# A change to a kernel

A Trainium2 kernel in raw Bass. Each change is traced through the code before it is run; then its result is given, and at the end why.

## The inputs

The reference program's inputs, by name, type and shape:

~~~text
x: float32 [16, 128, 256]
ctx_1024: float32 [16, 128, 128]
fside_BxSx2_0: float32 [16, 128, 2]
L0_xattn_Wq: float32 [256, 256]
L0_xattn_Wkv: float32 [128, 512]
L0_xattn_Wout: float32 [256, 256]
L0_xattn_bout: float32 [256]
L0_ffn_gate_w: float32 [32, 256]
L0_ffn_w_gate_up: float32 [32, 256, 352]
L0_ffn_w_down: float32 [32, 176, 256]
L0_ffn_ws_gate_up: float32 [256, 704]
L0_ffn_ws_down: float32 [352, 256]
~~~

## The kernel

This version passes the check below. Parts that the changes do not touch are left out, as marked.

~~~python
from contextlib import ExitStack
import numpy as np
import concourse.bass as bass
from concourse import mybir
ALU = mybir.AluOpType
ACT = mybir.ActivationFunctionType
AX = mybir.AxisListType
F32 = mybir.dt.float32
F16 = mybir.dt.float16
U32 = mybir.dt.uint32
P = 128
NB, D, DC = 16, 256, 128
NH, HD = 32, 8
QUADS, SLOT = NH // 4, 32
DK = D // P
MAXROW = 3 * HD
HALF = SLOT // 2
SCALE = float(1.0 / np.sqrt(np.float32(HD)))
EPS = 1e-5
TWO_PI = 6.283185
BIG = 12582912.0
NE, INNER, TOPK, CAP = 32, 176, 6, 48
GROUPS, TOPG = 8, 3
SHARED = 2 * INNER
ROUTE_SCALE = 16.0
WUP = 64.0
RESIDENT = 10
IH = INNER // 2
T = NB * P
NPAIR, LANE = NE // 2, 64
FIND = 8
class Batch:
    def __init__(self, half, par):
        self.half, self.par = half + par // 2, par % 2
        self.n = 2 * self.half + self.par
    def __add__(self, k):
        return Batch(self.half, self.par + k) if k >= 0 or self.par + k >= 0 else Batch(self.half - 1, self.par + k + 2)
def at_least(eng, sem, count):
    if not isinstance(count, int) or count > 0:
        eng.wait_ge(sem, count)
def build(nc, x, ctx_in, pos, wq, wkv, wout, bout, gate_w, w_gu, w_dn, ws_gu, ws_dn, out):
    with ExitStack() as es:
        def keep(name, shape, dt=F32):
            return es.enter_context(nc.sbuf_tensor(name, shape, dt))
        def sem(name):
            return es.enter_context(nc.semaphore(name))
        X = keep("X", [P, NB, D])
        identf = keep("identf", [P, P])
        st2 = keep("st2", [P, NB, 6])
        ring = Ring(nc, keep, sem, w_gu, w_dn)
# ... lines 51 to 54 left out
    def __init__(self, nc, keep, sem, w_gu, w_dn):
        gu = keep("ring_gu", [P, RESIDENT, 2, DK, 2 * INNER])
        dn = keep("ring_dn", [IH, RESIDENT, 2, 2, D])
        self.first_gu, self.first_dn = gu, dn
        self.gu, self.dn = ([t[:, n] for n in range(RESIDENT)] for t in (gu, dn))
        self.first_in = sem("first_in")
        self.pair_in = [sem(f"pair_in{n}") for n in range(RESIDENT)]
        self.sem = sem
        self.w_gu = w_gu.rearrange("e (c p) f -> p e c f", p=P)
        self.w_dn = w_dn.rearrange("e (p m) n -> p e m n", m=2)
        self.pairs_gu = w_gu.rearrange("(k e) (c p) f -> p k e c f", e=2, p=P)
        self.pairs_dn = w_dn.rearrange("(k e) (p m) n -> p k e m n", e=2, m=2)
    def more(self, memory):
        gu, dn = 2 * DK * 2 * INNER, 2 * 2 * D
# ... lines 69 to 76 left out
    def load(self, eng, pair):
        place = pair % len(self.gu)
        for e in range(2):
            eng.dma_start(self.gu[place][:, e], self.w_gu[:, 2 * pair + e]).then_inc(self.pair_in[place], 16)
        eng.dma_start(self.dn[place], self.w_dn[:, 2 * pair:2 * pair + 2]).then_inc(self.pair_in[place], 16)
    def wait(self, eng, pair):
        if pair < RESIDENT:
            eng.wait_ge(self.first_in, 48 * RESIDENT)
        else:
            eng.wait_ge(self.pair_in[pair % len(self.gu)], 48)
class Ahead:
    def __init__(self, nc, keep, sem, gate_w, ws_gu, ws_dn):
        self.gw = keep("gw", [NE, D])
        self.WSG = keep("WSG", [P, DK, 2, 2 * SHARED], F16)
        self.WSD = keep("WSD", [P, 3, D])
        self.zero = keep("zero", [P, D])
        self.gw_in, self.wsg_in, self.w2_in, self.zero_ok = sem("gw_in"), sem("wsg_in"), sem("w2_in"), sem("zero_ok")
        self.wsg_hi, self.wsg_lo = sem("wsg_hi"), sem("wsg_lo")
        self.sources = gate_w, ws_gu, ws_dn
    def load(self, eng, part, raw):
        gate_w, ws_gu, ws_dn = self.sources
        if part < DK:
            eng.dma_start(raw[:, part, :], ws_gu[part * P:part * P + P]).then_inc(self.wsg_in, 16)
        if part == DK:
            eng.dma_start(self.WSD[:, 0:2, :], ws_dn[0:2 * P].rearrange("(c p) n -> p c n", p=P)).then_inc(self.w2_in, 16)
        if part == DK + 1:
            eng.dma_start(self.WSD[0:SHARED - 2 * P, 2, :], ws_dn[2 * P:SHARED]).then_inc(self.w2_in, 16)
            eng.dma_start(self.gw[:, :], gate_w).then_inc(self.gw_in, 16)
    def split_hi(self, act, raw):
        act.wait_ge(self.wsg_in, 16 * DK)
        act.activation(self.WSG[:, :, 0, :], raw[:, :, :], ACT.Copy, scale=WUP).then_inc(self.wsg_hi, 1)
# ... lines 108 to 111 left out
    PARTS = DK + 2
def attention(nc, sem, X, identf, st2, ring, ahead, x, ctx_in, pos, wq, wkv, wout, bout):
    with ExitStack() as es:
        def sb(name, shape, dt=F32):
            return es.enter_context(nc.sbuf_tensor(name, shape, dt))
        POS = sb("POS", [P, NB, 2])
        WQ = sb("WQ", [P, DK, D])
        WKV = sb("WKV", [P, 2 * D])
        WO = sb("WO", [P, DK, D])
        BO = sb("BO", [P, D])
        identh = sb("identh", [P, P], F16)
        CT = [sb(f"CT{i}", [P, DC]) for i in range(2)]
# ... lines 124 to 132 left out
        V = [sb(f"V{i}", [P, NH * SLOT + SLOT]) for i in range(2)]
# ... lines 134 to 137 left out
        OT = sb("OT", [P, 4, P])
# ... lines 139 to 148 left out
        RC = sb("RC", [P, NB, 4, 2])
        RS = sb("RS", [P, NB, 4, 2])
        bank = [es.enter_context(nc.psum_tensor(f"bank{i}", [P, 512], F32)) for i in range(8)]
# ... lines 152 to 180 left out
        def inside(b, lo=0, hi=NB - 1):
            return not isinstance(b.n, int) or lo <= b.n <= hi
# ... lines 183 to 202 left out
        def _(sp):
            sp.dma_start(POS[:, :, :], pos.rearrange("b p a -> p b a")).then_inc(pos_in, 16)
            for c in range(4):
                sp.dma_start(X[:, 4 * c:4 * c + 4, :], xr[:, 4 * c:4 * c + 4, :]).then_inc(x_in[c], 16)
                if c == 0:
                    sp.dma_start(CT[0][:, :], ctx_in[0]).then_inc(ctx_in_s[0], 16)
                    sp.dma_start(WQ[:, :, :], wq.rearrange("(c p) n -> p c n", p=P)).then_inc(w_in, 16)
                    sp.dma_start(WKV[:, :], wkv).then_inc(w_in, 16)
                    sp.dma_start(WO[:, :, :], wout.rearrange("(c p) n -> p c n", p=P)).then_inc(w_in, 16)
                    sp.dma_start(BO[:, :], bout.rearrange("(a n) -> a n", a=1).broadcast_to([P, D])).then_inc(bo_in, 16)
            def period(b):
                m1, m4 = b + 1, b + 4
                if inside(m1):
                    if isinstance(b.n, int) and b.n < 1:
                        sp.wait_ge(kz_zero, 2)
                        sp.wait_ge(kT_ok, m1.n + 1)
                    else:
                        sp.wait_ge(exp_ok, QUADS * b.n)
                    for j in range(4):
                        sp.dma_start(kz[m1.par][32 * j:32 * j + 32, j, :, :],
                                     kT[32 * j:32 * j + 32, :, :]).then_inc(kz_in[m1.par], 16)
                for g in (1, 3, 5, 7):
                    who, half = (b, (g + 3) // 2) if g < 5 else (m1, (g - 5) // 2)
                    if inside(who):
                        k = 4 * who.n + half
                        sp.wait_ge(mxs_ok, k + 1)
                        sp.dma_start(qst[who.par][MAXROW:P:SLOT, 2 * half:2 * half + 2, :],
                                     mxs[half % 2][:, :]).then_inc(mr_in[half % 2], 16)
                    if g == 1 and inside(m4):
                        at_least(sp, xcT_mm, m4.n - 1)
                        sp.wait_ge(consts, 2)
                        sp.dma_start(CT[m4.par][:, :], ctx_in[m4.n]).then_inc(ctx_in_s[m4.par], 16)
            periods(sp, period)
        @block.gpsimd
        def _(pool):
            pool.memset(identf[:, :], 0.0).then_inc(consts, 1)
            pool.memset(identh[:, :], 0.0).then_inc(consts, 1)
            pool.wait_ge(consts, 2)
            for m in (identf, identh):
                pool.affine_select(out=m[:, :], in_=m[:, :], compare_op=ALU.not_equal, fill=1.0, base=0,
                                   pattern=[[-1, P]], channel_multiplier=1).then_inc(consts2, 1)
            for i in range(2):
                pool.memset(tokst[i][:, :, :, MAXROW:SLOT], 0.0).then_inc(consts2, 1)
            pool.wait_ge(consts2, 4)
            for i in range(2):
                pool.memset(tokst[i][:, 1, :, MAXROW:MAXROW + 1], 1.0).then_inc(consts2, 1)
            for i in range(2):
                pool.memset(V[i][:, :], 0.0).then_inc(consts, 1)
            pool.wait_ge(consts, 4)
            for i in range(2):
                pool.memset(Vh[i][:, :, :, HD], 1.0).then_inc(consts, 1)
            pool.memset(ahead.zero[:, :], 0.0).then_inc(ahead.zero_ok, 1)
            def add_bias(m):
                at_least(pool, xn_ok, m.n + 1)
                pool.tensor_tensor(X[:, m.n, :], X[:, m.n, :], BO[:, :], ALU.add).then_inc(x_biased, 1)
            pool.wait_ge(bo_in, 16)
            def period(b):
                if inside(b + 3):
                    add_bias(b + 3)
                    if isinstance(b.n, int) and b.n == -3:
                        for i in range(2):
                            pool.memset(kz[i][:, :, :, :].rearrange("p j q t -> p (j q t)").bitcast(F32), 0.0).then_inc(kz_zero, 1)
                    if not (isinstance(b.n, int) and b.n == -3):
                        split(pool, b + 3)
            periods(pool, period)
# ... lines 268 to 271 left out
            def std(a, e, k):
                act.wait_ge(mv1_ok, 2 * k + 2)
                act.activation(rs1[:, a:e, 0], nb1[:, a:e, 0], ACT.Sqrt).then_inc(std1, 1)
# ... lines 275 to 444 left out
            def project_k(m):
                at_least(pe, xcT_ok, m.n + 1)
                pe.matmul(M1[:, D:2 * D], xcT[m.par][:, DK, :], WKV[:, 0:D], start=True, stop=True)
# ... lines 448 to 463 left out
            def project_v(m):
                at_least(pe, x1_ok, m.n - 2)
                pe.matmul(M0[:, 0:D], xcT[m.par][:, DK, :], WKV[:, D:2 * D], start=True, stop=True).then_inc(v_mm, 1)
# ... lines 467 to 474 left out
            def transpose_max(m, half):
                pe.wait_ge(max_ok, QUADS * m.n + 2 * half + 2)
                pe.transpose(SB[1][:, 0:P // 2].bitcast(F16), mx[half % 2][:, :], identh[:, :]).then_inc(mxT_mm, 1)
# ... lines 478 to 551 left out
def mixture(nc, sem, X, identf, st2, ring, ahead, out):
    G4, R = 4, CAP // 4
    FC = [(0, 128), (128, 128), (256, SHARED - 256)]
    SPLIT = [(c, a, b) for c in range(DK) for a, b in ((0, 0), (0, 1), (1, 0))]
    AHEAD = 3
    HB = 6
    H_STORED = [16 * len(range(i, NB // 2, HB // 2)) for i in range(HB // 2)]
    ROW = D + NE
    with ExitStack() as es:
        def sb(name, shape, dt=F32):
            return es.enter_context(nc.sbuf_tensor(name, shape, dt))
        table = nc.dram_tensor("table", (T, ROW), F32, kind="Internal").ap()
        gw, WSG, WSD, zero, gw_in, w2_in = ahead.gw, ahead.WSG, ahead.WSD, ahead.zero, ahead.gw_in, ahead.w2_in
        odd = nc.dram_tensor("odd", (T + CAP, D), F32, kind="Internal").ap()
        hT = sb("hT", [P, 2, DK, T], F16)
        mv2 = sb("mv2", [P, NB, 2])
        rs2 = sb("rs2", [P, NB])
# ... lines 569 to 582 left out
        cum = sb("cum", [P, T + 2 * FIND], F16)
# ... lines 584 to 586 left out
        tok = sb("tok", [P, R])
        toki = sb("toki", [P, R], U32)
        own = sb("own", [P, NE])
        io64 = sb("io64", [P, 2 * LANE])
        place = sb("place", [P, R, 2 * LANE])
        tw = sb("tw", [P, R, 2, NE])
        xg = sb("xg", [P, R, ROW])
        chosen4 = xg[:, :, :].rearrange("p r d -> p (r d)")[:, 0:NB * G4 * NE // 2].bitcast(F16).rearrange("p (b g e) -> p b g e", b=NB, g=G4)
        xbT = sb("xbT", [P, DK, NE * CAP + LANE - CAP])
        sc = xbT[:, 0, 0:NB * NE].rearrange("p (b e) -> p b e", b=NB)
        eq = [xbT[:, 0, (2 + i) * NB * NE // 2:(3 + i) * NB * NE // 2].bitcast(F16).rearrange("p (b e) -> p b e", b=NB) for i in range(3)]
        gm, gif, *kp = (xbT[:, 1, i * NB * 8:(i + 1) * NB * 8].rearrange("p (b g) -> p b g", b=NB) for i in range(2 + TOPG))
        pcol = sb("pcol", [CAP, 1])
        twp = sb("twp", [P, 2, NE])
        wpair = sb("wpair", [P, NPAIR])
        inv = sb("inv", [CAP, NE])
        dst = sb("dst", [CAP, NE], U32)
        sg = [sb(f"sg{i}", [P, 512]) for i in range(2)]
        ac = [sb(f"ac{i}", [P, 3, 512]) for i in range(2)]
        ro = [sb(f"ro{i}", [P, D]) for i in range(2)]
        h = ac[1][:, :, :].rearrange("p f t -> p (f t)").rearrange("p (b d) -> p b d", d=D)
        acf = [ac[i][:, :, :].rearrange("p f t -> p (f t)") for i in range(2)]
        es_ = [acf[i][:, 0:INNER].rearrange("p (m q) -> p m q", m=2) for i in range(2)]
        ea = [acf[i][:, INNER:2 * INNER].rearrange("p (m q) -> p m q", m=2) for i in range(2)]
        eaT = [acf[i][0:IH, 2 * INNER:2 * INNER + 2 * P].rearrange("p (m q) -> p m q", m=2) for i in range(2)]
        ys = [acf[i // 2][:, 640 + D * (i % 2):640 + D * (i % 2) + D] for i in range(3)]
        bank = [es.enter_context(nc.psum_tensor(f"mbank{i}", [P, 512], F32)) for i in range(8)]
        GU, TB, LG = bank[0:4], bank[5:7], bank[7]
        DN = bank[4], bank[7]
        XB = bank[5], bank[0], bank[6], bank[1]
        EB, YB, ET = bank[0:3], bank[3:5], bank[5:7]
        mc_ok, mc2_ok = sem("mc_ok"), sem("mc2_ok")
        mv2_ok, std2, rs2_ok = sem("mv2_ok"), sem("std2"), sem("rs2_ok")
        hT_hi = sem("hT_hi")
        h_ok, h_in, hT_mm, hT_ok = sem("h_ok"), [sem(f"h_in{i}") for i in range(HB // 2)], sem("hT_mm"), sem("hT_ok")
        gwT_mm, gwT_hi, gwT_ok, lgT_mm, lgT_ok, lg_mm = (sem(n) for n in ("gwT_mm", "gwT_hi", "gwT_ok", "lgT_mm", "lgT_ok", "lg_mm"))
        route, sc_ok, ex_ok, wt_ok, wt_in = sem("route"), sem("sc_ok"), sem("ex_ok"), sem("wt_ok"), sem("wt_in")
        chosen_ok, cum_mm, cum_ok = sem("chosen_ok"), sem("cum_mm"), sem("cum_ok")
        ranks_ok, found_ok, toki_ok, xg_in = sem("ranks_ok"), sem("found_ok"), sem("toki_ok"), [sem(f"xg_in{r}") for r in range(R)]
        tw_ok, tw_mm, tw48_ok, dst_ok = sem("tw_ok"), sem("tw_mm"), sem("tw48_ok"), sem("dst_ok")
        xb_mm, xb_ok = sem("xb_mm"), [sem("xb_ok_even"), sem("xb_ok_odd")]
        up_mm, sg_ok, ac_ok, dn_mm, ro_ok = sem("up_mm"), sem("sg_ok"), sem("ac_ok"), sem("dn_mm"), sem("ro_ok")
        zero_in = sem("zero_in")
        ac3_ok = sem("ac3_ok")
        dn_ok, ro_in = sem("dn_ok"), sem("ro_in")
        eup_mm, es_ok, ea_ok, eaT_mm, eaT_ok, y_mm, ys_ok = (sem(n) for n in ("eup_mm", "es_ok", "ea_ok", "eaT_mm", "eaT_ok", "y_mm", "ys_ok"))
        sum_in = sem("sum_in")
        add_in = [sem("add_in_even"), sem("add_in_odd")]
        def product(c):
            return (ac_ok, c + 1) if c < 9 else (ac3_ok, c - 8)
        def tiles(k, half=None):
            a = 4 * k + (2 * half if half else 0)
            return range(a, a + (4 if half is None else 2))
        def place_rows(eng, copy, r):
            eng.wait_ge(xb_mm, r + 1)
            for c in range(DK):
                ins = copy(xbT[:, c, 0:NE * CAP].rearrange("p (e g r) -> p r g e", e=NE, g=G4)[:, r],
                           XB[r % 4][:, c * P:c * P + P].rearrange("p (g e) -> p g e", g=G4))
            ins.then_inc(xb_ok[r % 2], 1)
# ... lines 646 to 649 left out
        def _(sp):
            for j in range(NB // 2):
                sp.wait_ge(h_ok, 2 * j + 2)
                i = j % (HB // 2)
                sp.dma_start(table[2 * j * P:2 * j * P + 2 * P, 0:D].rearrange("(b p) d -> p b d", p=P),
                             h[:, 2 * i:2 * i + 2, :]).then_inc(h_in[i], 16)
            sp.wait_ge(ahead.zero_ok, 1)
            sp.dma_start(out[T:T + CAP, :], zero[0:CAP, :]).then_inc(zero_in, 16)
            sp.dma_start(odd[T:T + CAP, :], zero[0:CAP, :]).then_inc(zero_in, 16)
            sp.dma_start(odd[0:T, :].rearrange("(b p) d -> p b d", p=P), zero[:, :].unsqueeze(1).broadcast_to([P, NB, D])).then_inc(zero_in, 16)
            sp.wait_ge(wt_ok, 1)
            sp.dma_start(table[:, D:ROW].rearrange("(b p) e -> p b e", p=P), wt[:, :, :]).then_inc(wt_in, 16)
            for k in range(4):
                if k == 3:
                    sp.wait_ge(up_mm, 12)
                    ring.load(sp, RESIDENT)
                sp.wait_ge(ro_ok, 4 * k + 4)
                sp.dma_start(out[512 * k:512 * k + 512, :].rearrange("(b p) d -> p b d", p=P), X[:, 4 * k:4 * k + 4, :]).then_inc(ro_in, 16)
            sp.wait_ge(ro_in, 16 * 4)
            ring.load(sp, RESIDENT + 1)
            for k in range(RESIDENT + 2, NPAIR):
                sp.wait_ge(y_mm, k - RESIDENT - 1)
                ring.load(sp, k)
        @block.gpsimd
        def _(pool):
            pool.memset(tri[:, :], 1.0).then_inc(mc_ok, 1)
            pool.memset(carry[:, :], 0.0).then_inc(mc2_ok, 1)
            pool.wait_ge(mc_ok, 1)
            pool.affine_select(out=tri[:, 0:P], in_=tri[:, 0:P], compare_op=ALU.is_ge, fill=0.0, base=0,
                               pattern=[[1, P]], channel_multiplier=-1).then_inc(mc2_ok, 1)
            pool.iota(io8[:, :], [[1, GROUPS]], base=0, channel_multiplier=0, allow_small_or_imprecise_dtypes=True).then_inc(mc2_ok, 1)
            pool.iota(io32[:, :], [[1, NE]], base=0, channel_multiplier=0, allow_small_or_imprecise_dtypes=True).then_inc(mc2_ok, 1)
            pool.iota(io64[:, :], [[0, 2], [1, LANE]], base=0, channel_multiplier=0, allow_small_or_imprecise_dtypes=True).then_inc(mc2_ok, 1)
            pool.memset(xbT[:, :, NE * CAP:], 0.0).then_inc(mc2_ok, 1)
            pool.iota(pcol[:, :], [[0, 1]], base=0, channel_multiplier=1, allow_small_or_imprecise_dtypes=True).then_inc(mc2_ok, 1)
            for g in range(G4):
                rows = slice(NE * g, NE * g + NE)
                pool.wait_ge(mc2_ok, 7 + 2 * g)
                at_least(pool, ranks_ok, 2 * g)
                pool.iota(thr[rows, :], [[1, R]], base=R * g, channel_multiplier=0, allow_small_or_imprecise_dtypes=True).then_inc(mc2_ok, 1)
                pool.iota(own[rows, :], [[1, NE]], base=0, channel_multiplier=-1, allow_small_or_imprecise_dtypes=True).then_inc(mc2_ok, 1)
                for to in (ranks[rows, :], cum[rows, T:]):
# ... lines 692 to 696 left out
            def residual(k, half=None):
                for m in tiles(k, half):
                    pool.wait_ge(dn_ok, m + 1)
                    pool.tensor_tensor(X[:, m, :], X[:, m, :], ro[m % 2][:, :], ALU.add).then_inc(ro_ok, 1)
            def gather(i):
                for r in range(3 * i, 3 * i + 3):
                    pool.wait_ge(toki_ok, 1 + r // FIND)
                    pool.indirect_dma_start(xg[:, r, :], None, table[:, :], bass.IndirectOffsetOnAxis(ap=toki[:, r:r + 1], axis=0)
                                            ).then_inc(xg_in[r], 16)
# ... lines 706 to 723 left out
            gather(3)
            residual(2)
            residual(3)
            pool.wait_ge(zero_in, 48)
            pool.wait_ge(ro_in, 16 * 4)
            for k in range(NPAIR):
                for w, to in ((0, out), (1, odd)):
                    rows = slice(LANE * w, LANE * w + CAP)
                    pool.wait_ge(ys_ok, k + 1)
                    at_least(pool, add_in[w], 16 * k)
                    pool.indirect_dma_start(to[:, :], bass.IndirectOffsetOnAxis(ap=dst[:, 2 * k + w:2 * k + w + 1], axis=0),
                                            ys[k % 3][rows, :], None, compute_op=ALU.add).then_inc(add_in[w], 16)
            for w in range(2):
                pool.wait_ge(add_in[w], 16 * NPAIR)
            pool.dma_start(out[0:T, :], odd[0:T, :], accum_op=ALU.add, max_dma_last_dim=8192).then_inc(sum_in, 16)
            pool.wait_ge(sum_in, 16)
        @block.scalar
        def _(act):
            act.wait_ge(mv2_ok, 2)
# ... lines 743 to 751 left out
            def hi(m):
                act.wait_ge(hT_mm, m + 1)
                act.copy(hT[:, 0, :, m * P:m * P + P], TB[m % 2][:, 0:D].rearrange("p (c t) -> p c t", c=DK)).then_inc(hT_hi, 1)
# ... lines 755 to 759 left out
            def gate(k, f):
                c, n = 3 * k + f, FC[f][1]
                act.wait_ge(up_mm, c + 1)
                if c > 1:
                    act.wait_ge(*product(c - 2))
                act.activation(sg[c % 2][0:n, :], GU[2 * (c % 2)][0:n, :], ACT.Silu, scale=1 / WUP)
                if c == 3:
                    for i in range(HB // 2):
                        act.wait_ge(h_in[i], H_STORED[i])
                at_least(act, dn_mm, 4 * (k - 1))
                act.activation(ac[k % 2][0:n, f, :], GU[2 * (c % 2) + 1][0:n, :], ACT.Copy, scale=1 / WUP).then_inc(sg_ok, 1)
            def shared_rows(k, half=None):
                for m in tiles(k, half):
                    act.wait_ge(dn_mm, m + 1)
                    at_least(act, ro_ok, m - 1)
                    act.copy(ro[m % 2][:, :], DN[m % 2][:, 0:D]).then_inc(dn_ok, 1)
# ... lines 776 to 791 left out
            shared_rows(2, 0)
            gate(3, 2)
            shared_rows(2, 1)
            shared_rows(3)
            act.wait_ge(toki_ok, 2)
            for r in range(0, R, 2):
                place_rows(act, act.copy, r)
            def evac_eaT(k):
                act.wait_ge(eaT_mm, k + 1)
                at_least(act, y_mm, k - 1)
                act.copy(eaT[k % 2][:, :, :], ET[k % 2][0:IH, 0:2 * P].rearrange("p (m q) -> p m q", m=2)).then_inc(eaT_ok, 1)
            for k in range(NPAIR):
                act.wait_ge(eup_mm, k + 1)
                at_least(act, ea_ok, k - 1)
                act.activation(es_[k % 2][:, :, :], EB[k % 3][:, 0:INNER].rearrange("p (q m) -> p m q", m=2), ACT.Silu).then_inc(es_ok, 1)
                if k == 0:
                    evac_eaT(0)
                if k > 1:
                    evac_eaT(k - 1)
            evac_eaT(NPAIR - 1)
        @block.vector
        def _(dve):
            done = [0]
            def step(ins):
                done[0] += 1
                ins.then_inc(route, 1)
                dve.wait_ge(route, done[0])
# ... lines 819 to 903 left out
            for half, (a, e) in enumerate(((0, FIND), (FIND, R))):
                dve.max_index(found[:, a:a + FIND], ranks[:, a:a + FIND], cum[:, :]).then_inc(found_ok, 1)
                dve.wait_ge(found_ok, half + 1)
                dve.tensor_scalar(toki[:, a:e], found[:, a:e], float(T - 1), None, ALU.min).then_inc(toki_ok, 1)
            step(dve.tensor_scalar(tok[:, :], found[:, 0:R], float(T), None, ALU.min))
            for f in range(3):
                n = FC[f][1]
                dve.wait_ge(sg_ok, 9 + f + 1)
                dve.tensor_tensor(ac[1][0:n, f, :], ac[1][0:n, f, :], sg[(9 + f) % 2][0:n, :], ALU.mult).then_inc(ac3_ok, 1)
            own_r = own[:, :].unsqueeze(1).broadcast_to([P, R, NE])
            dve.tensor_tensor(tw[:, :, 0, :], own_r, tok[:, :].unsqueeze(2).broadcast_to([P, R, NE]), ALU.mult)
            for r in range(1, R, 2):
                place_rows(dve, dve.tensor_copy, r)
            for r in range(R):
                dve.wait_ge(xg_in[r], 16)
            dve.tensor_tensor(tw[:, :, 1, :], own_r, xg[:, :, D:ROW], ALU.mult).then_inc(tw_ok, 1)
            def places():
                dve.wait_ge(tw_mm, 1)
                step(dve.tensor_copy(twp[:, :, :], LG[:, 0:2 * NE].rearrange("p (a e) -> p a e", a=2)))
                step(dve.tensor_scalar(inv[:, :], twp[0:CAP, 0, :], float(T), pcol[:, :], ALU.is_ge, ALU.mult))
                dve.tensor_tensor(dst[:, :], inv[:, :], twp[0:CAP, 0, :], ALU.add)
                for w in range(2):
                    rows = slice(LANE * w, LANE * w + LANE)
                    step(dve.tensor_copy(wpair[rows, :], twp[rows, 1, w:NE:2]))
            def weighted(k):
                dve.wait_ge(y_mm, k + 1)
                for w in range(2):
                    at_least(dve, add_in[w], 16 * (k - 2))
                dve.tensor_scalar(ys[k % 3][:, :], YB[k % 2][:, 0:D], wpair[:, k:k + 1], None, ALU.mult).then_inc(ys_ok, 1)
            for k in range(NPAIR):
                dve.wait_ge(es_ok, k + 1)
                at_least(dve, eaT_mm, k - 1)
                dve.tensor_tensor(ea[k % 2][:, :, :], EB[k % 3][:, INNER:2 * INNER].rearrange("p (q m) -> p m q", m=2),
                                  es_[k % 2][:, :, :], ALU.mult).then_inc(ea_ok, 1)
                if k == 0:
                    places()
                    weighted(0)
                if k > 2:
                    weighted(k - 2)
            weighted(NPAIR - 2)
            weighted(NPAIR - 1)
        @block.tensor
        def _(pe):
# ... lines 947 to 977 left out
            def up(k, f):
                i, (a, n) = 3 * k + f, FC[f]
                at_least(pe, sg_ok, i - 1)
                for w in range(2):
                    for j, (c, u, v) in enumerate(SPLIT):
                        ins = pe.matmul(GU[2 * (i % 2) + w][0:n, :], WSG[:, c, u, w * SHARED + a:w * SHARED + a + n],
                                        hT[:, v, c, 512 * k:512 * k + 512], start=(j == 0), stop=(j == len(SPLIT) - 1))
                ins.then_inc(up_mm, 1)
            def down(m):
                k, j = m // 4, m % 4
                pe.wait_ge(*product(3 * k + 2))
                at_least(pe, dn_ok, m - 1)
                if m == 1:
                    pe.wait_ge(sc_ok, 1)
                for f in range(3):
                    n = FC[f][1]
                    ins = pe.matmul(DN[m % 2][:, 0:D], ac[k % 2][0:n, f, j * P:j * P + P], WSD[0:n, f, :], start=(f == 0), stop=(f == 2))
                ins.then_inc(dn_mm, 1)
            def cumulate(c):
                at_least(pe, cum_ok, c - 1)
                for i in range(4):
                    ins = pe.matmul(TB[c % 2][:, i * P:512], chosen4[:, 4 * c + i, :, :], tri[:, 0:512 - i * P], start=(i == 0), stop=(i == 3))
                ins.then_inc(cum_mm, 1)
# ... lines 1001 to 1012 left out
                down(m)
            up(2, 1)
            up(2, 2)
            up(3, 0)
            up(3, 1)
            for m in tiles(2, 0):
                down(m)
            up(3, 2)
            for m in (*tiles(2, 1), *tiles(3)):
                down(m)
            pe.wait_ge(sg_ok, 12)
            for r in range(R):
                pe.wait_ge(xg_in[r], 16)
                at_least(pe, xb_ok[r % 2], r // 2 - 1)
                for c in range(DK):
                    ins = pe.transpose(XB[r % 4][:, c * P:c * P + P], xg[:, r, c * P:c * P + P], identf[:, :])
                ins.then_inc(xb_mm, 1)
            def tokens_weights():
                pe.wait_ge(tw_ok, 1)
                pe.wait_ge(dn_ok, NB)
                for r in range(R):
                    ins = pe.matmul(LG[:, 0:2 * NE], place[:, r, :], tw[:, r, :, :], start=(r == 0), stop=(r == R - 1))
                ins.then_inc(tw_mm, 1)
            for w in range(2):
                pe.wait_ge(xb_ok[w], R // 2)
            def pair_up(k):
                place = k % len(ring.gu)
                ring.wait(pe, k)
                for c in range(DK):
                    for e in (2 * k, 2 * k + 1):
                        lane = slice(LANE * (e % 2), LANE * (e % 2) + LANE)
                        ins = pe.matmul(EB[k % 3][lane, 0:2 * INNER], xbT[:, c, e * CAP:e * CAP + LANE], ring.gu[place][:, e % 2, c, :],
                                        start=(c == 0), stop=(c == DK - 1), tile_position=(0, LANE * (e % 2)))
                ins.then_inc(eup_mm, 1)
            def pair_turn(k):
                pe.wait_ge(ea_ok, k + 1)
                at_least(pe, eaT_ok, k - 1)
                for m in range(2):
                    ins = pe.transpose(ET[k % 2][0:IH, m * P:m * P + P], ea[k % 2][:, m, :], identf[:, :])
                ins.then_inc(eaT_mm, 1)
            def pair_down(k):
                place = k % len(ring.gu)
                pe.wait_ge(eaT_ok, k + 1)
                at_least(pe, ys_ok, k - 1)
                for m in range(2):
                    for e in (2 * k, 2 * k + 1):
                        lane = slice(LANE * (e % 2), LANE * (e % 2) + LANE)
                        ins = pe.matmul(YB[k % 2][lane, 0:D], eaT[k % 2][:, m, lane], ring.dn[place][:, e % 2, m, :],
                                        start=(m == 0), stop=(m == 1), tile_position=(0, LANE * (e % 2)))
                ins.then_inc(y_mm, 1)
            for k in range(NPAIR):
                at_least(pe, ea_ok, k - 2)
                pair_up(k)
                if k == 0:
                    tokens_weights()
                    pair_turn(0)
                    pair_down(0)
                if k > 1:
                    pair_turn(k - 1)
                if k > 2:
                    pair_down(k - 2)
            pair_turn(NPAIR - 1)
            pair_down(NPAIR - 2)
            pair_down(NPAIR - 1)
_INS = ["x", "ctx_1024", "fside_BxSx2_0", "L0_xattn_Wq", "L0_xattn_Wkv", "L0_xattn_Wout", "L0_xattn_bout",
        "L0_ffn_gate_w", "L0_ffn_w_gate_up", "L0_ffn_w_down", "L0_ffn_ws_gate_up", "L0_ffn_ws_down"]
def kernel(**inputs):
    import concourse.bacc as bacc
    from concourse.bass_utils import run_bass_kernel_spmd
    nc = bacc.Bacc("TRN2", target_bir_lowering=False, num_devices=1)
    arrays, args = {}, []
    for name in _INS:
        a = np.ascontiguousarray(inputs[name])
        arrays[f"in_{name}"] = a
        args.append(nc.dram_tensor(f"in_{name}", a.shape, F32, kind="ExternalInput").ap())
    out = nc.dram_tensor("out", (T + CAP, D), F32, kind="ExternalOutput").ap()
    build(nc, *args, out)
    r = run_bass_kernel_spmd(nc, [arrays], core_ids=[0])
    return r.results[0]["out"][:T].reshape(NB, P, D)
~~~

## The check

Each version is built for the chip and then run in the instruction-level simulator with its race detector on. The run must end, and the outputs must be finite and agree with the reference within bounds. A version can fail by a data race, a semaphore race, a deadlock, NaN or inf, wrong values, a read of memory that it has not written, or a refusal by the build. The simulator fills memory that was never written with NaN and refuses most reads of bytes that still belong to an earlier tile.

## Change 1, to the kernel above

~~~diff
--- before.py
+++ after.py
@@ -28,6 +28,8 @@
 IH = INNER // 2
 T = NB * P
 NPAIR, LANE = NE // 2, 64
+GANG = 4
+USED = LANE + CAP
 FIND = 8
 class Batch:
     def __init__(self, half, par):
@@ -557,12 +559,14 @@
     HB = 6
     H_STORED = [16 * len(range(i, NB // 2, HB // 2)) for i in range(HB // 2)]
     ROW = D + NE
+    SAME = [sum(GANG - i for i in range(j)) * P for j in range(GANG + 1)]
+    YW = 5
     with ExitStack() as es:
         def sb(name, shape, dt=F32):
             return es.enter_context(nc.sbuf_tensor(name, shape, dt))
         table = nc.dram_tensor("table", (T, ROW), F32, kind="Internal").ap()
         gw, WSG, WSD, zero, gw_in, w2_in = ahead.gw, ahead.WSG, ahead.WSD, ahead.zero, ahead.gw_in, ahead.w2_in
-        odd = nc.dram_tensor("odd", (T + CAP, D), F32, kind="Internal").ap()
+        acc = nc.dram_tensor("acc", (T + GANG * P, D), F32, kind="Internal").ap()
         hT = sb("hT", [P, 2, DK, T], F16)
         mv2 = sb("mv2", [P, NB, 2])
         rs2 = sb("rs2", [P, NB])
@@ -596,11 +600,20 @@
         sc = xbT[:, 0, 0:NB * NE].rearrange("p (b e) -> p b e", b=NB)
         eq = [xbT[:, 0, (2 + i) * NB * NE // 2:(3 + i) * NB * NE // 2].bitcast(F16).rearrange("p (b e) -> p b e", b=NB) for i in range(3)]
         gm, gif, *kp = (xbT[:, 1, i * NB * 8:(i + 1) * NB * 8].rearrange("p (b g) -> p b g", b=NB) for i in range(2 + TOPG))
-        pcol = sb("pcol", [CAP, 1])
-        twp = sb("twp", [P, 2, NE])
         wpair = sb("wpair", [P, NPAIR])
-        inv = sb("inv", [CAP, NE])
-        dst = sb("dst", [CAP, NE], U32)
+        tpair = sb("tpair", [P, NPAIR])
+        spare = sb("spare", [P, NPAIR])
+        again = sb("again", [P, NPAIR])
+        moved = sb("moved", [P, NPAIR])
+        limit = sb("limit", [P, 1])
+        lift = sb("lift", [P, 1])
+        dst = sb("dst", [P, NPAIR], U32)
+        ones = sb("ones", [P, P], F16)
+        same1 = sb("same1", [P, SAME[GANG]], F16)
+        same = WSD[:, :, :].rearrange("p c n -> p (c n)").bitcast(F16)[:, 0:SAME[GANG]], same1
+        tokrow = cum[:, 0:NPAIR * P].rearrange("p (k l) -> p k l", k=NPAIR)
+        spread = xbT[:, 0, 0:NPAIR * P // 2].bitcast(F16).rearrange("p (k l) -> p k l", k=NPAIR)
+        yw = [WSG[:, :, :, :].rearrange("p c a f -> p (c a f)")[:, 2 * D * i:2 * D * i + 2 * D].rearrange("p (a n) -> p a n", a=2) for i in range(YW)]
         sg = [sb(f"sg{i}", [P, 512]) for i in range(2)]
         ac = [sb(f"ac{i}", [P, 3, 512]) for i in range(2)]
         ro = [sb(f"ro{i}", [P, D]) for i in range(2)]
@@ -609,12 +622,13 @@
         es_ = [acf[i][:, 0:INNER].rearrange("p (m q) -> p m q", m=2) for i in range(2)]
         ea = [acf[i][:, INNER:2 * INNER].rearrange("p (m q) -> p m q", m=2) for i in range(2)]
         eaT = [acf[i][0:IH, 2 * INNER:2 * INNER + 2 * P].rearrange("p (m q) -> p m q", m=2) for i in range(2)]
-        ys = [acf[i // 2][:, 640 + D * (i % 2):640 + D * (i % 2) + D] for i in range(3)]
+        ys = [acf[i // 2][:, 640 + D * (i % 2):640 + D * (i % 2) + D] for i in range(GANG)]
         bank = [es.enter_context(nc.psum_tensor(f"mbank{i}", [P, 512], F32)) for i in range(8)]
         GU, TB, LG = bank[0:4], bank[5:7], bank[7]
         DN = bank[4], bank[7]
         XB = bank[5], bank[0], bank[6], bank[1]
-        EB, YB, ET = bank[0:3], bank[3:5], bank[5:7]
+        EB, YB, ET = bank[0:2], bank[3:5], bank[5:7]
+        ZB = bank[2], bank[7]
         mc_ok, mc2_ok = sem("mc_ok"), sem("mc2_ok")
         mv2_ok, std2, rs2_ok = sem("mv2_ok"), sem("std2"), sem("rs2_ok")
         hT_hi = sem("hT_hi")
@@ -623,15 +637,17 @@
         route, sc_ok, ex_ok, wt_ok, wt_in = sem("route"), sem("sc_ok"), sem("ex_ok"), sem("wt_ok"), sem("wt_in")
         chosen_ok, cum_mm, cum_ok = sem("chosen_ok"), sem("cum_mm"), sem("cum_ok")
         ranks_ok, found_ok, toki_ok, xg_in = sem("ranks_ok"), sem("found_ok"), sem("toki_ok"), [sem(f"xg_in{r}") for r in range(R)]
-        tw_ok, tw_mm, tw48_ok, dst_ok = sem("tw_ok"), sem("tw_mm"), sem("tw48_ok"), sem("dst_ok")
+        tw_ok, tw_mm, dst_ok = sem("tw_ok"), sem("tw_mm"), sem("dst_ok")
         xb_mm, xb_ok = sem("xb_mm"), [sem("xb_ok_even"), sem("xb_ok_odd")]
         up_mm, sg_ok, ac_ok, dn_mm, ro_ok = sem("up_mm"), sem("sg_ok"), sem("ac_ok"), sem("dn_mm"), sem("ro_ok")
         zero_in = sem("zero_in")
         ac3_ok = sem("ac3_ok")
         dn_ok, ro_in = sem("dn_ok"), sem("ro_in")
         eup_mm, es_ok, ea_ok, eaT_mm, eaT_ok, y_mm, ys_ok = (sem(n) for n in ("eup_mm", "es_ok", "ea_ok", "eaT_mm", "eaT_ok", "y_mm", "ys_ok"))
-        sum_in = sem("sum_in")
-        add_in = [sem("add_in_even"), sem("add_in_odd")]
+        sum_in, yw_ok = sem("sum_in"), sem("yw_ok")
+        add_in = [sem(f"add_in{j}") for j in range(GANG)]
+        tt_ok, tt_mm, tp_ok, spread_ok, row_mm, row_ok = (sem(n) for n in ("tt_ok", "tt_mm", "tp_ok", "spread_ok", "row_mm", "row_ok"))
+        flag, same_ok, yhi_ok, z_mm, lanes_ok = sem("flag"), sem("same_ok"), sem("yhi_ok"), sem("z_mm"), sem("lanes_ok")
         def product(c):
             return (ac_ok, c + 1) if c < 9 else (ac3_ok, c - 8)
         def tiles(k, half=None):
@@ -655,8 +671,7 @@
                              h[:, 2 * i:2 * i + 2, :]).then_inc(h_in[i], 16)
             sp.wait_ge(ahead.zero_ok, 1)
             sp.dma_start(out[T:T + CAP, :], zero[0:CAP, :]).then_inc(zero_in, 16)
-            sp.dma_start(odd[T:T + CAP, :], zero[0:CAP, :]).then_inc(zero_in, 16)
-            sp.dma_start(odd[0:T, :].rearrange("(b p) d -> p b d", p=P), zero[:, :].unsqueeze(1).broadcast_to([P, NB, D])).then_inc(zero_in, 16)
+            sp.dma_start(acc[T:T + GANG * P, :].rearrange("(b p) d -> p b d", p=P), zero[:, :].unsqueeze(1).broadcast_to([P, GANG, D])).then_inc(zero_in, 16)
             sp.wait_ge(wt_ok, 1)
             sp.dma_start(table[:, D:ROW].rearrange("(b p) e -> p b e", p=P), wt[:, :, :]).then_inc(wt_in, 16)
             for k in range(4):
@@ -664,12 +679,19 @@
                     sp.wait_ge(up_mm, 12)
                     ring.load(sp, RESIDENT)
                 sp.wait_ge(ro_ok, 4 * k + 4)
-                sp.dma_start(out[512 * k:512 * k + 512, :].rearrange("(b p) d -> p b d", p=P), X[:, 4 * k:4 * k + 4, :]).then_inc(ro_in, 16)
+                sp.dma_start(acc[512 * k:512 * k + 512, :].rearrange("(b p) d -> p b d", p=P), X[:, 4 * k:4 * k + 4, :]).then_inc(ro_in, 16)
             sp.wait_ge(ro_in, 16 * 4)
             ring.load(sp, RESIDENT + 1)
             for k in range(RESIDENT + 2, NPAIR):
                 sp.wait_ge(y_mm, k - RESIDENT - 1)
                 ring.load(sp, k)
+            for j in range(GANG):
+                sp.wait_ge(add_in[j], 16 * (NPAIR // GANG))
+            for k in range(4):
+                rows = slice(T // 4 * k, T // 4 * k + T // 4)
+                sp.dma_start(out[rows, :].rearrange("(p r) d -> p (r d)", p=P), acc[rows, :].rearrange("(p r) d -> p (r d)", p=P)).then_inc(sum_in, 16)
+            sp.wait_ge(zero_in, 32)
+            sp.wait_ge(sum_in, 64)
         @block.gpsimd
         def _(pool):
             pool.memset(tri[:, :], 1.0).then_inc(mc_ok, 1)
@@ -681,7 +703,17 @@
             pool.iota(io32[:, :], [[1, NE]], base=0, channel_multiplier=0, allow_small_or_imprecise_dtypes=True).then_inc(mc2_ok, 1)
             pool.iota(io64[:, :], [[0, 2], [1, LANE]], base=0, channel_multiplier=0, allow_small_or_imprecise_dtypes=True).then_inc(mc2_ok, 1)
             pool.memset(xbT[:, :, NE * CAP:], 0.0).then_inc(mc2_ok, 1)
-            pool.iota(pcol[:, :], [[0, 1]], base=0, channel_multiplier=1, allow_small_or_imprecise_dtypes=True).then_inc(mc2_ok, 1)
+            pool.memset(ones[:, :], 1.0).then_inc(mc2_ok, 1)
+            pool.iota(spare[:, :], [[0, NPAIR // GANG], [P, GANG]], base=T, channel_multiplier=1, allow_small_or_imprecise_dtypes=True).then_inc(lanes_ok, 1)
+            for w in range(2):
+                pool.wait_ge(lanes_ok, 1 + 3 * w)
+                a = LANE * w
+                pool.memset(limit[a:a + LANE, :], 1.0 + w).then_inc(lanes_ok, 1)
+                pool.memset(lift[a:a + LANE, :], T + 2.0).then_inc(lanes_ok, 1)
+                pool.wait_ge(lanes_ok, 3 + 3 * w)
+                pool.affine_select(out=lift[a:a + LANE, :], in_=lift[a:a + LANE, :], compare_op=ALU.is_ge, fill=0.0, base=-CAP,
+                                   pattern=[[0, 1]], channel_multiplier=1).then_inc(lanes_ok, 1)
+            pool.wait_ge(lanes_ok, 7)
             for g in range(G4):
                 rows = slice(NE * g, NE * g + NE)
                 pool.wait_ge(mc2_ok, 7 + 2 * g)
@@ -724,19 +756,17 @@
             gather(3)
             residual(2)
             residual(3)
-            pool.wait_ge(zero_in, 48)
+            pool.wait_ge(zero_in, 32)
             pool.wait_ge(ro_in, 16 * 4)
+            pool.wait_ge(dst_ok, 1)
             for k in range(NPAIR):
-                for w, to in ((0, out), (1, odd)):
-                    rows = slice(LANE * w, LANE * w + CAP)
-                    pool.wait_ge(ys_ok, k + 1)
-                    at_least(pool, add_in[w], 16 * k)
-                    pool.indirect_dma_start(to[:, :], bass.IndirectOffsetOnAxis(ap=dst[:, 2 * k + w:2 * k + w + 1], axis=0),
-                                            ys[k % 3][rows, :], None, compute_op=ALU.add).then_inc(add_in[w], 16)
-            for w in range(2):
-                pool.wait_ge(add_in[w], 16 * NPAIR)
-            pool.dma_start(out[0:T, :], odd[0:T, :], accum_op=ALU.add, max_dma_last_dim=8192).then_inc(sum_in, 16)
-            pool.wait_ge(sum_in, 16)
+                j = k % GANG
+                pool.wait_ge(ys_ok, k + 1)
+                if j == 0 and k:
+                    for i in range(GANG):
+                        pool.wait_ge(add_in[i], 16 * (k // GANG))
+                pool.indirect_dma_start(acc[:, :], bass.IndirectOffsetOnAxis(ap=dst[0:USED, k:k + 1], axis=0),
+                                        ys[j][0:USED, :], None, compute_op=ALU.add).then_inc(add_in[j], 16)
         @block.scalar
         def _(act):
             act.wait_ge(mv2_ok, 2)
@@ -793,6 +823,9 @@
             gate(3, 2)
             shared_rows(2, 1)
             shared_rows(3)
+            for g in range(NPAIR // GANG):
+                act.wait_ge(row_mm, g + 1)
+                act.copy(tokrow[:, GANG * g:GANG * g + GANG, :], TB[g % 2][:, :].rearrange("p (k l) -> p k l", k=GANG)).then_inc(row_ok, 1)
             act.wait_ge(toki_ok, 2)
             for r in range(0, R, 2):
                 place_rows(act, act.copy, r)
@@ -800,15 +833,21 @@
                 act.wait_ge(eaT_mm, k + 1)
                 at_least(act, y_mm, k - 1)
                 act.copy(eaT[k % 2][:, :, :], ET[k % 2][0:IH, 0:2 * P].rearrange("p (m q) -> p m q", m=2)).then_inc(eaT_ok, 1)
+            def evac_z(k):
+                act.wait_ge(z_mm, k + 1)
+                at_least(act, add_in[k % GANG], 16 * (k // GANG))
+                act.copy(ys[k % GANG][:, :], ZB[k % 2][:, 0:D]).then_inc(ys_ok, 1)
             for k in range(NPAIR):
                 act.wait_ge(eup_mm, k + 1)
                 at_least(act, ea_ok, k - 1)
-                act.activation(es_[k % 2][:, :, :], EB[k % 3][:, 0:INNER].rearrange("p (q m) -> p m q", m=2), ACT.Silu).then_inc(es_ok, 1)
-                if k == 0:
-                    evac_eaT(0)
-                if k > 1:
+                act.activation(es_[k % 2][:, :, :], EB[k % 2][:, 0:INNER].rearrange("p (q m) -> p m q", m=2), ACT.Silu).then_inc(es_ok, 1)
+                if k > 0:
                     evac_eaT(k - 1)
+                if k > 2:
+                    evac_z(k - 3)
             evac_eaT(NPAIR - 1)
+            for k in range(NPAIR - 3, NPAIR):
+                evac_z(k)
         @block.vector
         def _(dve):
             done = [0]
@@ -906,39 +945,67 @@
                 dve.wait_ge(found_ok, half + 1)
                 dve.tensor_scalar(toki[:, a:e], found[:, a:e], float(T - 1), None, ALU.min).then_inc(toki_ok, 1)
             step(dve.tensor_scalar(tok[:, :], found[:, 0:R], float(T), None, ALU.min))
+            own_r = own[:, :].unsqueeze(1).broadcast_to([P, R, NE])
+            dve.tensor_tensor(tw[:, :, 0, :], own_r, tok[:, :].unsqueeze(2).broadcast_to([P, R, NE]), ALU.mult).then_inc(tt_ok, 1)
+            dve.wait_ge(lanes_ok, 7)
+            dve.wait_ge(tt_mm, 1)
+            for w in range(2):
+                rows = slice(LANE * w, LANE * w + LANE)
+                dve.tensor_scalar(tpair[rows, :], TB[0][rows, w:NE:2], lift[rows, :], None, ALU.add).then_inc(tp_ok, 1)
+            dve.wait_ge(tp_ok, 2)
+            dve.tensor_tensor(spread[:, :, :], identf[:, :].unsqueeze(1).broadcast_to([P, NPAIR, P]),
+                              tpair[:, :].unsqueeze(2).broadcast_to([P, NPAIR, P]), ALU.mult).then_inc(spread_ok, 1)
             for f in range(3):
                 n = FC[f][1]
                 dve.wait_ge(sg_ok, 9 + f + 1)
                 dve.tensor_tensor(ac[1][0:n, f, :], ac[1][0:n, f, :], sg[(9 + f) % 2][0:n, :], ALU.mult).then_inc(ac3_ok, 1)
-            own_r = own[:, :].unsqueeze(1).broadcast_to([P, R, NE])
-            dve.tensor_tensor(tw[:, :, 0, :], own_r, tok[:, :].unsqueeze(2).broadcast_to([P, R, NE]), ALU.mult)
+            dve.wait_ge(row_ok, NPAIR // GANG)
+            for k in range(NPAIR):
+                later = tokrow[:, k:k + GANG - k % GANG, :].rearrange("p k l -> p (k l)")[:, LANE:]
+                n = (GANG - k % GANG) * P - LANE
+                dve.tensor_scalar(sg[0][:, 0:n], later, tpair[:, k:k + 1], None, ALU.is_equal, ALU.add,
+                                  accum_out=again[:, k:k + 1]).then_inc(flag, 1)
+                dve.wait_ge(flag, k + 1)
+            dve.tensor_scalar(again[:, :], again[:, :], limit[:, :], None, ALU.is_ge).then_inc(flag, 1)
+            dve.wait_ge(flag, NPAIR + 1)
+            dve.scalar_tensor_tensor(out=again[:, :], in0=tpair[:, :], scalar=float(T), in1=again[:, :], op0=ALU.is_ge, op1=ALU.max).then_inc(flag, 1)
+            dve.tensor_tensor(moved[:, :], spare[:, :], tpair[:, :], ALU.subtract).then_inc(flag, 1)
+            dve.wait_ge(flag, NPAIR + 3)
+            dve.tensor_tensor(moved[:, :], moved[:, :], again[:, :], ALU.mult).then_inc(flag, 1)
+            dve.wait_ge(flag, NPAIR + 4)
+            dve.tensor_tensor(dst[:, :], moved[:, :], tpair[:, :], ALU.add).then_inc(dst_ok, 1)
             for r in range(1, R, 2):
                 place_rows(dve, dve.tensor_copy, r)
             for r in range(R):
                 dve.wait_ge(xg_in[r], 16)
             dve.tensor_tensor(tw[:, :, 1, :], own_r, xg[:, :, D:ROW], ALU.mult).then_inc(tw_ok, 1)
-            def places():
+            def weights():
                 dve.wait_ge(tw_mm, 1)
-                step(dve.tensor_copy(twp[:, :, :], LG[:, 0:2 * NE].rearrange("p (a e) -> p a e", a=2)))
-                step(dve.tensor_scalar(inv[:, :], twp[0:CAP, 0, :], float(T), pcol[:, :], ALU.is_ge, ALU.mult))
-                dve.tensor_tensor(dst[:, :], inv[:, :], twp[0:CAP, 0, :], ALU.add)
                 for w in range(2):
                     rows = slice(LANE * w, LANE * w + LANE)
-                    step(dve.tensor_copy(wpair[rows, :], twp[rows, 1, w:NE:2]))
+                    step(dve.tensor_copy(wpair[rows, :], ZB[1][rows, w:NE:2]))
+            def matches(k):
+                g, j = k // GANG, k % GANG
+                at_least(dve, z_mm, (g - 1) * GANG)
+                n = (GANG - j) * P
+                dve.tensor_scalar(same[g % 2][:, SAME[j]:SAME[j] + n], tokrow[:, k:k + GANG - j, :].rearrange("p k l -> p (k l)"),
+                                  tpair[:, k:k + 1], None, ALU.is_equal).then_inc(same_ok, 1)
             def weighted(k):
                 dve.wait_ge(y_mm, k + 1)
-                for w in range(2):
-                    at_least(dve, add_in[w], 16 * (k - 2))
-                dve.tensor_scalar(ys[k % 3][:, :], YB[k % 2][:, 0:D], wpair[:, k:k + 1], None, ALU.mult).then_inc(ys_ok, 1)
+                at_least(dve, z_mm, k // GANG * GANG if k % GANG == 0 else k - 1)
+                dve.tensor_scalar(yw[k % YW][:, 0, :], YB[k % 2][:, 0:D], wpair[:, k:k + 1], None, ALU.mult).then_inc(yhi_ok, 1)
+                dve.wait_ge(yhi_ok, k + 1)
+                dve.scalar_tensor_tensor(out=yw[k % YW][:, 1, :], in0=YB[k % 2][:, 0:D], scalar=wpair[:, k:k + 1], in1=yw[k % YW][:, 0, :],
+                                         op0=ALU.mult, op1=ALU.subtract).then_inc(yw_ok, 1)
             for k in range(NPAIR):
                 dve.wait_ge(es_ok, k + 1)
                 at_least(dve, eaT_mm, k - 1)
-                dve.tensor_tensor(ea[k % 2][:, :, :], EB[k % 3][:, INNER:2 * INNER].rearrange("p (q m) -> p m q", m=2),
+                dve.tensor_tensor(ea[k % 2][:, :, :], EB[k % 2][:, INNER:2 * INNER].rearrange("p (q m) -> p m q", m=2),
                                   es_[k % 2][:, :, :], ALU.mult).then_inc(ea_ok, 1)
                 if k == 0:
-                    places()
-                    weighted(0)
-                if k > 2:
+                    weights()
+                matches(k)
+                if k > 1:
                     weighted(k - 2)
             weighted(NPAIR - 2)
             weighted(NPAIR - 1)
@@ -993,6 +1060,16 @@
                     n = FC[f][1]
                     ins = pe.matmul(DN[m % 2][:, 0:D], ac[k % 2][0:n, f, j * P:j * P + P], WSD[0:n, f, :], start=(f == 0), stop=(f == 2))
                 ins.then_inc(dn_mm, 1)
+            def slot_tokens():
+                pe.wait_ge(tt_ok, 1)
+                for r in range(R):
+                    ins = pe.matmul(TB[0][:, 0:NE], place[:, r, :], tw[:, r, 0, :], start=(r == 0), stop=(r == R - 1))
+                ins.then_inc(tt_mm, 1)
+            def token_rows():
+                pe.wait_ge(spread_ok, 1)
+                for g in range(NPAIR // GANG):
+                    at_least(pe, row_ok, g - 1)
+                    pe.matmul(TB[g % 2][:, :], ones[:, :], spread[:, GANG * g:GANG * g + GANG, :], start=True, stop=True).then_inc(row_mm, 1)
             def cumulate(c):
                 at_least(pe, cum_ok, c - 1)
                 for i in range(4):
@@ -1013,25 +1090,30 @@
                 down(m)
             up(2, 1)
             up(2, 2)
+            slot_tokens()
             up(3, 0)
             up(3, 1)
             for m in tiles(2, 0):
                 down(m)
             up(3, 2)
-            for m in (*tiles(2, 1), *tiles(3)):
+            for m in tiles(2, 1):
+                down(m)
+            token_rows()
+            for m in tiles(3):
                 down(m)
             pe.wait_ge(sg_ok, 12)
+            pe.wait_ge(row_ok, NPAIR // GANG)
             for r in range(R):
                 pe.wait_ge(xg_in[r], 16)
                 at_least(pe, xb_ok[r % 2], r // 2 - 1)
                 for c in range(DK):
                     ins = pe.transpose(XB[r % 4][:, c * P:c * P + P], xg[:, r, c * P:c * P + P], identf[:, :])
                 ins.then_inc(xb_mm, 1)
-            def tokens_weights():
+            def slot_weights():
                 pe.wait_ge(tw_ok, 1)
                 pe.wait_ge(dn_ok, NB)
                 for r in range(R):
-                    ins = pe.matmul(LG[:, 0:2 * NE], place[:, r, :], tw[:, r, :, :], start=(r == 0), stop=(r == R - 1))
+                    ins = pe.matmul(ZB[1][:, 0:NE], place[:, r, :], tw[:, r, 1, :], start=(r == 0), stop=(r == R - 1))
                 ins.then_inc(tw_mm, 1)
             for w in range(2):
                 pe.wait_ge(xb_ok[w], R // 2)
@@ -1041,7 +1123,7 @@
                 for c in range(DK):
                     for e in (2 * k, 2 * k + 1):
                         lane = slice(LANE * (e % 2), LANE * (e % 2) + LANE)
-                        ins = pe.matmul(EB[k % 3][lane, 0:2 * INNER], xbT[:, c, e * CAP:e * CAP + LANE], ring.gu[place][:, e % 2, c, :],
+                        ins = pe.matmul(EB[k % 2][lane, 0:2 * INNER], xbT[:, c, e * CAP:e * CAP + LANE], ring.gu[place][:, e % 2, c, :],
                                         start=(c == 0), stop=(c == DK - 1), tile_position=(0, LANE * (e % 2)))
                 ins.then_inc(eup_mm, 1)
             def pair_turn(k):
@@ -1053,27 +1135,43 @@
             def pair_down(k):
                 place = k % len(ring.gu)
                 pe.wait_ge(eaT_ok, k + 1)
-                at_least(pe, ys_ok, k - 1)
+                at_least(pe, yw_ok, k - 1)
                 for m in range(2):
                     for e in (2 * k, 2 * k + 1):
                         lane = slice(LANE * (e % 2), LANE * (e % 2) + LANE)
                         ins = pe.matmul(YB[k % 2][lane, 0:D], eaT[k % 2][:, m, lane], ring.dn[place][:, e % 2, m, :],
                                         start=(m == 0), stop=(m == 1), tile_position=(0, LANE * (e % 2)))
                 ins.then_inc(y_mm, 1)
+            def combine(k):
+                g, j = k // GANG, k % GANG
+                pe.wait_ge(yw_ok, k + 1)
+                pe.wait_ge(same_ok, k + 1)
+                at_least(pe, ys_ok, k - 1)
+                if k == 1:
+                    pe.wait_ge(es_ok, 1)
+                for i in range(j + 1):
+                    a = SAME[i] + (j - i) * P
+                    for half in range(2):
+                        ins = pe.matmul(ZB[k % 2][:, 0:D], same[g % 2][:, a:a + P], yw[(k - j + i) % YW][:, half, :],
+                                        start=(i + half == 0), stop=(i == j and half == 1))
+                ins.then_inc(z_mm, 1)
             for k in range(NPAIR):
-                at_least(pe, ea_ok, k - 2)
+                at_least(pe, ea_ok, k - 1)
                 pair_up(k)
                 if k == 0:
-                    tokens_weights()
-                    pair_turn(0)
-                    pair_down(0)
+                    slot_weights()
+                if k > 0:
+                    pair_turn(k - 1)
                 if k > 1:
-                    pair_turn(k - 1)
+                    pair_down(k - 2)
                 if k > 2:
-                    pair_down(k - 2)
+                    combine(k - 3)
             pair_turn(NPAIR - 1)
             pair_down(NPAIR - 2)
+            combine(NPAIR - 3)
             pair_down(NPAIR - 1)
+            combine(NPAIR - 2)
+            combine(NPAIR - 1)
 _INS = ["x", "ctx_1024", "fside_BxSx2_0", "L0_xattn_Wq", "L0_xattn_Wkv", "L0_xattn_Wout", "L0_xattn_bout",
         "L0_ffn_gate_w", "L0_ffn_w_gate_up", "L0_ffn_w_down", "L0_ffn_ws_gate_up", "L0_ffn_ws_down"]
 def kernel(**inputs):
~~~

### Trace

1. The hunks in order.
 - Constants: GANG = 4, USED = 112. SAME = [0, 512, 896, 1152, 1280], YW = 5.
 - DRAM `odd` becomes `acc` with T + 512 rows.
 - SBUF: `tpair`, `spare`, `again`, `moved`, `limit`, `lift`, `dst`, `ones`, `same1` are new. Views are laid over WSD (`same[0]`), `cum` (`tokrow`), xbT (`spread`) and WSG (`yw`). `ys` has four slots.
 - PSUM: EB is banks 0-1, ZB is banks 2 and 7.
 - Semaphores: tw48_ok goes; `tt_*`, `tp_ok`, `spread_ok`, `row_mm`, `row_ok`, `flag`, `same_ok`, `yhi_ok`, `yw_ok`, `z_mm`, `lanes_ok` and four `add_in` are added.
 - sp: stores go to `acc`, and a final copy to `out` follows.
 - pool: `ones`, `spare`, `limit` and `lift` are filled, and there is one scatter per pair.
 - act: four `tokrow` copies after `shared_rows(3)`, and `evac_z`.
 - dve: token columns, duplicate flags, `dst`, `matches`, split `weighted`.
 - pe: `slot_tokens` after `up(2, 2)`, `token_rows` between `tiles(2, 1)` and `tiles(3)`, `combine`.

2. Do the views fit? `yw` needs 5 x 512 = 2560 fp16 of WSG's 2 x 2 x 704 = 2816. `same[0]` needs 1280 of WSD's 768 x 2 = 1536. `tokrow` needs 16 x 128 = 2048 of `cum`'s 2064. `spread` takes 1024 fp32 columns of xbT, as 2048 fp16. All fit. SBUF growth is a few KiB at most and the total cannot be formed from the printed lines.

3. Are the pool setup counts right? Before the `g` loop, mc2_ok collects carry, affine_select, io8, io32, io64, the xbT memset and `ones`: 7, which matches `pool.wait_ge(mc2_ok, 7 + 2 * g)` at g = 0, so replacing `pcol` by `ones` keeps the count. lanes_ok: `spare` gives 1; w = 0 waits 1, adds two, waits 3, adds one (4); w = 1 waits 4, reaches 6, waits 6, ends at 7. `pool.wait_ge(lanes_ok, 7)` and dve's same wait are met. Pool needs nothing from other engines for these.

4. Does fp16 keep the token numbers? Tokens are 0 to 2047, an empty slot holds T = 2048, and the dead lanes hold 0 + `T + 2.0` = 2050. All are exact in fp16 (even numbers from 2048 to 4096 are). Empty slots and repeats go to `spare`, at most 2048 + 128 x 3 + 127 = 2559, inside `acc`'s 2560 rows.

5. Can `slot_tokens` be reached and passed? PE waits `tt_ok` 1 after `up(2, 2)`. dve increments it right after `tok`, before the products with sg_ok 10 to 12, so on the printed lines it does not need `up(3, 0)`. dve then waits `tt_mm` 1, which PE supplies at that point. The dve lines before `max_index`, and who fills `place`, are left out. On the printed lines this handshake closes: tt_ok, tt_mm, two increments of tp_ok, then `spread_ok`.

6. PE up to `token_rows`. `up(3, 0)`, `up(3, 1)`, `up(3, 2)` wait sg_ok 8, 9, 10. `tiles(2, 0)` is range(8, 10) because half = 0 is not None, and `tiles(2, 1)` is range(10, 12). `down(10)` needs dn_ok 9 and `down(11)` needs dn_ok 10; act's `shared_rows(2, 0)` brings dn_ok to 10 before `gate(3, 2)`. `gate(3, 2)` waits `product(9)`, ac3_ok 1, from dve after `spread_ok`; dve gets sg_ok 10 from gate (3, 0). So PE completes `down(11)` with dn_mm = 12.

7. `token_rows` on PE, by hand: four trips, since NPAIR // GANG = 4, each with `at_least(pe, row_ok, g - 1)`.
 - g = 0: count -1, no wait; writes TB[0], row_mm 1.
 - g = 1: count 0, no wait; writes TB[1], row_mm 2.
 - g = 2: count 1, so PE waits row_ok >= 1.
 - g = 3: count 2.
 What increments row_ok? Only act's `act.copy(tokrow[...], TB[g % 2]...).then_inc(row_ok, 1)`; the name is new, so no left-out old line can hold another.

8. Does act reach that copy? Act's order is `gate(3, 2)`, `shared_rows(2, 1)`, `shared_rows(3)`, then the loop with `act.wait_ge(row_mm, g + 1)`. `shared_rows(2, 1)` handles m = 10, 11 and needs dn_mm 11 and 12: both present. `shared_rows(3)` starts with m = 12: `act.wait_ge(dn_mm, m + 1)`, dn_mm >= 13.

9. Who brings dn_mm to 13? `down(12)`, the first trip of `for m in tiles(3): down(m)`. On PE that loop stands after `token_rows()`. PE sits at g = 2 waiting for row_ok 1; act sits before its first copy waiting for dn_mm 13. Could another engine open either? dn_mm is incremented only in `down`, on PE, and row_ok only on act. Could PE run `down(12)` past the wait? The Trainium skill's TensorE page allows only LDWEIGHTS to be pulled ahead; MATMULs stay in program order. The cycle therefore stands, whatever the timing.

10. Does anything soften it? In the old code the same `shared_rows(3)` was fed directly: `for m in (*tiles(2, 1), *tiles(3))` had no wait on act's later work between. The new waits put act's later work in front of PE's down(12). The other engines follow: dve stops at `dve.wait_ge(row_ok, 4)`, pool at `residual(3)` for dn_ok 13, sp at ro_ok 16.

11. Remaining places, briefly. Act's tokrow writes follow dve's `max_index` reads of `cum` through tt_ok, tt_mm, tp_ok, spread_ok and row_mm. `yw` and `same` are first written after es_ok 1, hence after PE's first eup_mm, later in PE's order than every `up` and `down`, so WSG and WSD are free. `weighted` for k = 4 waits z_mm 4, and `combine(3)` comes on PE before `pair_down(5)`, so no cycle appears there. None of this is reached in the run.

12. Weighing. Nothing printed shows an operand that the build must refuse, and no race appears before the stop. The first fault met is certain on every schedule: PE in `token_rows` at g = 2 needs row_ok 1, act needs dn_mm 13 before it can give it, and dn_mm 13 is behind PE's wait. The forecast is a deadlock.

Verdict before the run: it deadlocks (chance of passing: 3 in 100).

### Result

The version deadlocked.

~~~text
DeadlockException: Deadlock detected!
simulate(): machine quiescent with 25 timeline(s) still parked — deadlock:
  core 0 I-3191: parked on SemWait { wait: SyncWait { sync_type: semaphore, id: 225, ant_name: Some("ro_ok"), wait_mode: sem_ge_imm, wait_value: Some(16), wait_reg: None }, receive_overhead_ns: 0 }
  core 0 I-3365: parked on SemWait { wait: SyncWait { sync_type: semaphore, id: 228, ant_name: Some("dn_ok"), wait_mode: sem_ge_imm, wait_value: Some(13), wait_reg: None }, receive_overhead_ns: 35 }
  core 0 I-3619: parked on SemWait { wait: SyncWait { sync_type: semaphore, id: 224, ant_name: Some("dn_mm"), wait_mode: sem_ge_imm, wait_value: Some(13), wait_reg: None }, receive_overhead_ns: 4 }
  core 0 I-4019: parked on SemWait { wait: SyncWait { sync_type: semaphore, id: 248, ant_name: Some("row_ok"), wait_mode: sem_ge_imm, wait_value: Some(4), wait_reg: None }, receive_overhead_ns: 7 }
[cut]
~~~

## Trying a fix

Step 9 found this cycle. Act's `shared_rows(3)` is the `dn_mm` 13 line; pool's `residual(3)` is `dn_ok` 13, dve's flag section `row_ok` 4, sp's last store `ro_ok` 16. PE's own `row_ok` 1 wait is in the cut part. `down(12)` must precede `token_rows()`.

~~~diff
--- before.py
+++ after.py
@@ -1097,9 +1097,7 @@
                 down(m)
             up(3, 2)
-            for m in tiles(2, 1):
+            for m in (*tiles(2, 1), *tiles(3)):
                 down(m)
             token_rows()
-            for m in tiles(3):
-                down(m)
             pe.wait_ge(sg_ok, 12)
             pe.wait_ge(row_ok, NPAIR // GANG)
~~~

All sixteen `down` calls now precede PE's first `row_ok` wait, so act can finish `shared_rows(3)` and copy the rows. `down(12)` needs only `ac3_ok` 3 and `dn_ok` 11, both supplied earlier. PE's `ac3_ok` 3 wait also orders dve's reads of `sg[0]` before its flag writes. The expert counts close by hand. The risk is a race over reused memory or wrong values in the duplicate logic, which the deadlock hid. Chance of passing: 77 in 100.

The patched version passed the check.

The run confirms that the repaired order ends with the checked result; it was not run on a chip. The patch cures the cycle and gives up running `token_rows()` ahead of `down(12)`. It can now start only once act has copied tiles 12 and 13, since `down(15)` first waits dn_ok 14; its first two trips may still overlap act's copies of tiles 14 and 15. PE's `row_ok` 1 wait is not among the printed lines; that it stood parked there is read from the code, and the printed `dn_mm` 13 and `row_ok` 4 agree with it. "`down(12)` must precede `token_rows()`" is too strong: moving act's copy loop above `shared_rows(3)` would break the cycle as well. It is also not enough by itself: with act's order kept, all four of `down(12)` to `down(15)` must precede PE's wait at g = 2, because act's first copy stands behind the whole of `shared_rows(3)`.

## Why change 1 failed

The rule comes from the code: a `wait_ge` holds its engine until the count arrives, and no later instruction of that engine can supply what another engine needs first. Before the change `tiles(2, 1)` and `tiles(3)` fed act in one loop, with no wait on act's later work between. By the code's waits a chip would hang as well (not run); the Trainium skill's TensorE page keeps MATMULs in program order.

The trace in hindsight. Steps 7 to 9 decided it, and they hold. Step 1 is false in two names: `dst` is listed as new, but it existed as [CAP, NE] and becomes [P, NPAIR]; `add_in` had two semaphores already and grows to four. These counts hold on recount: mc2_ok 7, lanes_ok 7, dn_mm 12, spare row 2559. The message bears out step 10's stops. Step 5 left open the dve lines before `max_index` and the filling of `place`; the parked waits show that the failing run got beyond `slot_tokens`. That run never reached step 11's pair code; the patched version ran it and passed.

To carry over. When a producer loop with a back-pressure wait is inserted between two parts of a consumer's feed, check that the engine that answers it does so before any wait that the later part must satisfy; here compare PE's `token_rows()` before `down(12)` with act's `shared_rows(3)` before the `tokrow` copies.
